# A change to a kernel

A Trainium2 kernel in Tile for eight cores. Each change is traced through the code before it is run; then its result is given, and at the end why.

## The inputs

From the reference program:

~~~python
kernel_name = 'mk_macaron_d1_jaxref_r8_2fffa6'
~~~

The reference program's inputs, by name, type and shape, before any split over the cores:

~~~text
L0_attn_hidden_states: bfloat16 [8, 256, 512]
L0_attn_Wq: bfloat16 [4096, 512]
L0_attn_Wk: bfloat16 [1024, 512]
L0_attn_Wv: bfloat16 [1024, 512]
L0_attn_Wo: bfloat16 [512, 4096]
L0_ffn_router_w: bfloat16 [512, 16]
L0_ffn_router_b: bfloat16 [16]
L0_ffn_router_bias: bfloat16 [16]
L0_ffn_ew1: bfloat16 [16, 512, 128]
L0_ffn_eb1: bfloat16 [16, 128]
L0_ffn_ew2: bfloat16 [16, 512, 128]
L0_ffn_eb2: bfloat16 [16, 128]
L0_ffn_ew3: bfloat16 [16, 128, 512]
L0_ffn_eb3: bfloat16 [16, 512]
L0_ffn_sw1: bfloat16 [512, 256]
L0_ffn_sb1: bfloat16 [256]
L0_ffn_sw2: bfloat16 [512, 256]
L0_ffn_sb2: bfloat16 [256]
L0_ffn_sw3: bfloat16 [256, 512]
L0_ffn_sb3: bfloat16 [512]
~~~

## The kernel

This version passes the check below.

~~~python
import numpy as np
import ml_dtypes
import concourse.tile as tile
import concourse.bass as bass
from concourse import mybir
from concourse.kernels.custom_comms.operand import get_peer_info
from concourse.libnrt import PhysicalAddress, logical_to_physical_core_id
BF = mybir.dt.bfloat16
F32 = mybir.dt.float32
U32 = mybir.dt.uint32
I32 = mybir.dt.int32
ACTF = mybir.ActivationFunctionType
ALU = mybir.AluOpType
AX = mybir.AxisListType
ET = mybir.EngineType
S, E, H, KV, D = 256, 512, 32, 8, 128
NE, INTER, SI = 16, 128, 256
WARM0, WARM1, WARM2, WARM3 = 40, 4, 26, 5
NS = 5
SCALE = 1.0 / float(np.sqrt(D))
NEG = -1e30
WHY = "an index that max_index found in a row of 16"
WHYN = "a count of 16 flags"
def input_shard_spec():
    return {"L0_attn_hidden_states": (("core_a", "core_b", "hbm"), None, None)}
def kernel(tc, ins, outs):
    nc = tc.nc
    out = outs[0]
    x_in = ins["L0_attn_hidden_states"]
    def I(k):
        h = ins["L0_ffn_" + k]
        return h[tuple(slice(None) for _ in h.shape)]
    Wq, Wk, Wv, Wo = (ins["L0_attn_W" + c] for c in "qkvo")
    inv = 1.0 / (10000.0 ** (np.arange(0, D, 2, dtype=np.float32) / D))
    ang = np.arange(S, dtype=np.float32)[None, :] * inv[:, None]
    ang = np.concatenate([ang, ang], 0)
    sgn = np.concatenate([np.ones((64, 1)), -np.ones((64, 1))], 0)
    tabs = np.stack([np.cos(ang), np.sin(ang) * sgn], 1).astype(ml_dtypes.bfloat16)
    tabs_d = nc.inline_tensor(tabs, name="rope_tabs")
    ii = np.arange(128)
    mA = np.where(ii[None, :] >= ii[:, None], 0.0, NEG)
    mB = np.where(ii[None, :] <= ii[:, None], 0.0, NEG)
    eye = np.eye(128)
    io = np.concatenate([np.tile(np.arange(16)[None], (128, 1)), np.arange(128)[:, None], np.full((128, 1), -0.5)], 1)
    cst = np.concatenate([eye, np.ones((128, 16)), 2 * eye, io, 0.5 * eye, 4 * eye], 1).astype(ml_dtypes.bfloat16)
    cst_d = nc.inline_tensor(cst, name="cst_tab")
    msk = np.concatenate([np.tile(mA, 4), np.tile(mB, 4)], 1).astype(ml_dtypes.bfloat16)
    msk_d = nc.inline_tensor(msk, name="msk_tab")
    with (
        tc.sbuf_pool(name="w", bufs=1) as W,
        tc.sbuf_pool(name="a", bufs=1) as A,
        tc.sbuf_pool(name="t", bufs=2) as T,
        tc.psum_pool(name="ps", bufs=4) as PS,
        tc.psum_pool(name="tp", bufs=2) as PT,
        tc.psum_pool(name="acc", bufs=2) as PA,
    ):
        zero = W.tile([128, 128], BF, name="zero")
        nc.vector.memset(zero[:], 0.0)
        tiny = W.tile([128, 1], F32, name="tiny")
        nc.scalar.activation(tiny[:], zero[:, 0:1], ACTF.Exp)
        x = [A.tile([128, E], BF, name=f"x{t}") for t in range(2)]
        for t in range(2):
            nc.sync.dma_start(x[t][:], x_in[0, t * 128:(t + 1) * 128, :])
        cs = W.tile([128, 546], BF, name="cs")
        nc.sync.dma_start(cs[:], cst_d[:])
        ident, ones, ident2, identh, ident4 = cs[:, 0:128], cs[:, 128:144], cs[:, 144:272], cs[:, 290:418], cs[:, 418:546]
        rw = W.tile([128, 4, NE], BF, name="rw")
        nc.sync.dma_start(rw[:], I("router_w").rearrange("(p c) e -> p c e", c=4))
        rbb = W.tile([128, 2, NE], BF, name="rbb")
        nc.sync.dma_start(rbb[:, 0, :], I("router_b")[None, :].broadcast_to([128, NE]))
        nc.sync.dma_start(rbb[:, 1, :], I("router_bias")[None, :].broadcast_to([128, NE]))
        iot = W.tile([128, 18], F32, name="iot")
        nc.gpsimd.tensor_copy(iot[:], cs[:, 272:290])
        iota, iotap = iot[:, 0:16], iot[0:16, 16:17]
        mhalf_t = W.tile([128, 1], F32, name="mhalf")
        nc.vector.memset(mhalf_t[:], -0.5)
        mhalf = mhalf_t[:]
        sb = W.tile([2, 2, 128], BF, name="sb")
        nc.gpsimd.dma_start(sb[:, 0, :], I("sb1").rearrange("(a b) -> a b", b=128))
        nc.gpsimd.dma_start(sb[:, 1, :], I("sb2").rearrange("(a b) -> a b", b=128))
        sw1 = W.tile([128, 4, SI], BF, name="sw1")
        sw2 = W.tile([128, 4, SI], BF, name="sw2")
        sw3 = W.tile([128, 2, E], BF, name="sw3")
        nc.sync.dma_start(sw1[:], I("sw1").rearrange("(p c) i -> p c i", c=4))
        nc.sync.dma_start(sw2[:], I("sw2").rearrange("(p c) i -> p c i", c=4))
        nc.sync.dma_start(sw3[:], I("sw3").rearrange("(k p) e -> p k e", p=128))
        eb = W.tile([16, 2, 128], BF, name="eb")
        nc.sync.dma_start(eb[:, 0, :], I("eb1"))
        nc.sync.dma_start(eb[:, 1, :], I("eb2"))
        b3 = W.tile([17, E], BF, name="b3")
        nc.sync.dma_start(b3[0:16, :], I("eb3"))
        nc.sync.dma_start(b3[16:17, :], I("sb3")[None, :])
        b3x2 = W.tile([17, E], BF, name="b3x2")
        msk_t = W.tile([128, 1024], BF, name="msk")
        mask = [msk_t[:, 0:512], msk_t[:, 512:1024]]
        tabs_t = W.tile([128, 2, S], BF, name="tabs")
        big = W.tile([128, 3, NE, E], BF, name="big")
        bigf = big[:].rearrange("p a b c -> p (a b c)")
        WvT = bigf[:, 0:4096].rearrange("p (c n) -> p c n", c=4)
        WkT = bigf[:, 4096:8192].rearrange("p (c n) -> p c n", c=4)
        WqT = [bigf[:, 8192 + 2048 * g:8192 + 2048 * (g + 1)].rearrange("p (c n) -> p c n", c=4) for g in range(KV)]
        WoT = W.tile([128, KV, 4, E], BF, name="WoT")
        nc.sync.dma_start_transpose(WvT, Wv[:, :])
        def load_attn_weights():
            nc.sync.dma_start_transpose(WkT, Wk[:, :])
            for g in range(KV + 4):
                if g < KV:
                    nc.sync.dma_start_transpose(WqT[g], Wq[g * 512:(g + 1) * 512, :])
                if g == 0:
                    nc.sync.dma_start(tabs_t[:], tabs_d[:])
                    nc.sync.dma_start(msk_t[:], msk_d[:])
                if g >= 4:
                    nc.sync.dma_start_transpose(WoT[:, g - 4], Wo[:, (g - 4) * 512:(g - 3) * 512])
        def psum(shape, dt, name):
            return PS.tile(shape, dt, name=name, tag="ps")
        def warm(n):
            wp = psum([128, 128], F32, "warm")
            for _ in range(n):
                nc.tensor.matmul(wp[:], lhsT=zero[:], rhs=zero[:], start=True, stop=True)
        warm(WARM0)
        sbT = W.tile([128, 4], F32, name="sbT")
        sbh = W.tile([128, 2], F32, name="sbh")
        def shared_bias():
            sb_ps = psum([128, 4], F32, "sb_ps")
            for j in range(2):
                nc.tensor.matmul(sb_ps[:, 2 * j:2 * j + 2], lhsT=sb[:, j, :], rhs=ident[0:2, 0:2], start=True, stop=True)
            nc.vector.tensor_copy(sbT[:], sb_ps[:])
            nc.vector.tensor_scalar(sbh[:], sb_ps[:, 0:2], 0.5, None, ALU.mult)
        def layernorm_steps(src, strided, dst, eps=1e-5, copy=None, on_act=False):
            st = T.tile([128, 6], F32, name="st")
            nc.vector.bn_stats(st[:], src)
            if copy is not None:
                nc.scalar.copy(copy, src)
                src = copy
            if on_act:
                yield
            mv = T.tile([128, 2], F32, name="mv")
            nc.vector.bn_aggr(mv[:], st[:])
            ve = T.tile([128, 1], F32, name="ve")
            nc.vector.tensor_scalar(ve[:], mv[:, 1:2], eps, None, ALU.add)
            yield
            rstd = T.tile([128, 1], F32, name="rstd")
            nc.gpsimd.tensor_tensor(rstd[:], ve[:], mhalf, ALU.pow)
            yield
            xn = T.tile([128, E], BF, name="xn")
            nc.vector.tensor_scalar(xn[:], src, mv[:, 0:1], rstd[:], ALU.subtract, ALU.mult)
            yield
            tp = PT.tile([128, 4, 128], BF, name="tpx", tag="tp")
            for c in range(4):
                src_c = xn[:].rearrange("p (q c) -> p c q", c=4)[:, c, :] if strided else xn[:, c * 128:(c + 1) * 128]
                nc.tensor.transpose(tp[:, c, :], src_c, ident)
            yield
            (nc.scalar.copy if on_act else nc.vector.tensor_copy)(dst, tp[:])
            yield
        class FFN:
            def __init__(self, srcs, tag, resident, copies=None, steps=False):
                self.steps = self.route(srcs, tag, resident, copies or [None] * len(srcs))
                self.hs = [[] for _ in srcs]
                self.acc = [None] * len(srcs)
                if not steps:
                    for _ in self.steps:
                        pass
            def route(self, srcs, tag, resident, copies):
                self.nt, self.tag, self.resident = nt, _, _ = len(srcs), tag, resident
                self.n = n = 128 * nt
                self.xT = A.tile([128, 4, n], BF, name="xT_" + tag)
                self.gT = A.tile([17, n], BF, name="gT_" + tag)
                lns = [layernorm_steps(srcs[t], True, self.xT[:, :, t * 128:(t + 1) * 128], copy=copies[t]) for t in range(nt)]
                for _ in range(5):
                    for ln in lns:
                        next(ln)
                    yield
                lg = psum([128, nt, NE], F32, "lg")
                for t in range(nt):
                    for c in range(4):
                        nc.tensor.matmul(lg[:, t, :], lhsT=self.xT[:, c, t * 128:(t + 1) * 128], rhs=rw[:, c, :],
                                         start=(c == 0), stop=(c == 3))
                yield "logits"
                l = T.tile([128, nt, NE], F32, name="l" + str(nt))
                nc.vector.tensor_tensor(l[:], lg[:], rbb[:, 0:1, :].broadcast_to([128, nt, NE]), ALU.add)
                nm = T.tile([128, nt], F32, name="nm" + str(nt))
                nc.vector.tensor_reduce(nm[:], l[:], axis=AX.X, op=ALU.max, negate=True)
                yield "maxed"
                ex = T.tile([128, nt, NE], F32, name="ex" + str(nt))
                sm = T.tile([128, nt], F32, name="sm" + str(nt))
                for t in range(nt):
                    nc.scalar.activation(ex[:, t, :], l[:, t, :], ACTF.Exp, bias=nm[:, t:t + 1], accum_out=sm[:, t:t + 1])
                yield
                rs = T.tile([128, nt], F32, name="rs" + str(nt))
                nc.vector.reciprocal(rs[:], sm[:])
                sc = T.tile([128, nt, NE], F32, name="sc" + str(nt))
                m8 = T.tile([128, nt, 8], F32, name="m8" + str(nt))
                i8 = T.tile([128, nt, 8], U32, name="i8" + str(nt))
                for t in range(nt):
                    nc.vector.scalar_tensor_tensor(sc[:, t, :], ex[:, t, :], rs[:, t:t + 1], rbb[:, 1, :], ALU.mult, ALU.add)
                for t in range(nt):
                    nc.vector.max(m8[:, t, :], sc[:, t, :])
                for t in range(nt):
                    nc.vector.max_index(i8[:, t, :], m8[:, t, :], sc[:, t, :])
                oh = T.tile([128, nt, 2, NE], BF, name="oh" + str(nt))
                nc.vector.tensor_tensor(oh[:], iota[:, None, None, :].broadcast_to([128, nt, 2, NE]),
                                        i8[:, :, 0:2, None].broadcast_to([128, nt, 2, NE]), ALU.is_equal)
                nz = T.tile([128, nt, NE], BF, name="nz" + str(nt))
                nc.vector.tensor_tensor(nz[:], oh[:, :, 0, :], oh[:, :, 1, :], ALU.add)
                yield
                cn = psum([16, NE], F32, "cn")
                for t in range(nt):
                    nc.tensor.matmul(cn[:], lhsT=ones, rhs=nz[:, t, :], start=(t == 0), stop=(t == nt - 1))
                gab = T.tile([128, nt, 2, NE], F32, name="gab" + str(nt))
                nc.vector.tensor_tensor(gab[:], oh[:], m8[:, :, 0:2, None].broadcast_to([128, nt, 2, NE]), ALU.mult)
                gate = T.tile([128, nt, 17], BF, name="gate" + str(nt))
                nc.gpsimd.memset(gate[:, :, 16:17], 1.0)
                nc.vector.tensor_tensor(gate[:, :, 0:16], gab[:, :, 0, :], gab[:, :, 1, :], ALU.add)
                yield "counted"
                key = T.tile([16, NE], F32, name="key")
                nc.vector.scalar_tensor_tensor(key[:], cn[:], 32.0, iota[0:16, :], ALU.mult, ALU.add)
                self.ixlo = A.tile([16, 8], U32, name="ixlo_" + tag)
                self.idx = idx = A.tile([16, 16], U32, name="idx_" + tag)
                k8 = T.tile([16, 8], F32, name="k8")
                nc.vector.max(k8[:], key[:])
                nc.vector.max_index(self.ixlo[:], k8[:], key[:])
                self.regs = {}
                key2 = T.tile([16, NE], F32, name="key2")
                nc.vector.match_replace(key2[:], k8[:], key[:], -1.0)
                self.nf = T.tile([16, NE], F32, name="nf")
                nact = T.tile([16, 1], F32, name="nact")
                nc.vector.tensor_scalar(self.nf[:], key[:], 31.5, 0.0, ALU.is_gt, ALU.add, accum_out=nact[:])
                k8b = T.tile([16, 8], F32, name="k8b")
                nc.vector.max(k8b[:], key2[:])
                self.ni = A.tile([16, 1], I32, name="ni_" + tag)
                nc.vector.tensor_copy(self.ni[:], nact[:])
                nc.vector.max_index(idx[:, 8:16], k8b[:], key2[:])
                nc.vector.tensor_copy(idx[:, 0:8], self.ixlo[:])
                self.P = A.tile([16, 16], BF, name="P_" + tag)
                nc.vector.tensor_scalar(self.P[:], idx[:], iotap, None, ALU.is_equal)
                yield "ranked"
                gps = PT.tile([17, n], BF, name="gps", tag="tp")
                for t in range(nt):
                    nc.tensor.transpose(gps[:, t * 128:(t + 1) * 128], gate[:, t, :], ident)
                self.G = A.tile([128, NE, n], BF, name="G_" + tag, tag={"f1": "qT", "f20": "G", "f21": "kT"}[tag])
                yield
                bps = psum([128, 2, 16], F32, "bps")
                for j in range(2):
                    nc.tensor.matmul(bps[:, j, :], lhsT=eb[:, j, :], rhs=self.P[:], start=True, stop=True)
                nc.vector.tensor_copy(self.gT[:], gps[:])
                yield
                self.bT = A.tile([128, 2, 16], F32, name="bT_" + tag)
                nc.vector.tensor_copy(self.bT[:], bps[:])
                self.bh = A.tile([128, 16], F32, name="bh_" + tag)
                nc.vector.tensor_scalar(self.bh[:], bps[:, 0, :], 0.5, None, ALU.mult)
                self.w = {}
            def load_regs(self, s0, n):
                _, vals = nc.values_load_multi_w_load_instructions(
                    (self.ixlo if s0 + n <= 8 else self.idx)[0:1, s0:s0 + n], engines=[ET.PE] if self.resident else [ET.SP], min_val=0,
                    max_val=NE - 1, skip_runtime_bounds_check_because=WHY)
                for j, v in enumerate(vals):
                    self.regs[s0 + j] = v
                    if self.resident:
                        self.w[s0 + j] = [big[:, k, bass.ds(v, 1), :].rearrange("p o i -> p (o i)") for k in range(3)]
            def load(self, s, e=None):
                e = self.regs[s] if e is None else e
                w = W.tile([128, 3, E], BF, name=f"slot{s}_{self.tag}", tag=f"sl{s}")
                for j, nm in enumerate(("ew1", "ew2")):
                    nc.sync.dma_start(w[:, j, :].rearrange("p (c i) -> p c i", c=4),
                                  I(nm)[bass.ds(e, 1)].rearrange("o (p c) i -> p (o c) i", c=4))
                self.last_load = nc.sync.dma_start(w[:, 2, :], I("ew3")[bass.ds(e, 1)].rearrange("o p e -> p (o e)"))
                self.w[s] = [w[:, k, :] for k in range(3)]
            def gates(self, s0, ns):
                n = self.n
                per = 512 // n
                for s in range(s0, s0 + ns, per):
                    per = min(per, s0 + ns - s)
                    gp = psum([128, per, n], F32, "gp")
                    for j in range(per):
                        nc.tensor.matmul(gp[:, j, :], lhsT=self.P[:, s + j:s + j + 1].broadcast_to([16, 128]),
                                         rhs=self.gT[0:16, :], start=True, stop=True)
                    nc.scalar.copy(self.G[:, s:s + per, :], gp[:])
            def hidden(self, ts, w1, w2, bh, b1, b2, w3, g, spread=False):
                lo, n = ts[0] * 128, 128 * len(ts)
                hp = psum([128, 2, n], F32, "hp")
                for j, w in enumerate((w1, w2)):
                    for c in range(4):
                        nc.tensor.matmul(hp[:, j, :], lhsT=w(c), rhs=self.xT[:, c, lo:lo + n],
                                         start=(c == 0), stop=(c == 3))
                if not self.resident:
                    s1 = T.tile([128, n], BF, name="s1", bufs=2)
                    nc.scalar.activation(s1[:], hp[:, 0, :], ACTF.Silu, bias=b1)
                    return ts, hp, s1, None, b2, w3, g
                za = T.tile([128, n], F32, name="za", bufs=3)
                nc.scalar.activation(za[:], hp[:, 0, :], ACTF.Identity, bias=b1)
                if g is not None:
                    gz = T.tile([128, n], F32, name="gz", bufs=3)
                    nc.gpsimd.tensor_tensor(gz[:], za[:], g, ALU.mult)
                    za = gz
                th = T.tile([128, n], F32, name="th", bufs=3)
                nc.scalar.activation(th[:], hp[:, 0, :], ACTF.Tanh, bias=bh, scale=0.5)
                if spread:
                    hb = T.tile([128, n], F32, name="hb", bufs=2)
                    nc.scalar.activation(hb[:], hp[:, 1, :], ACTF.Identity, bias=b2)
                    u = T.tile([128, n], F32, name="zz", bufs=2)
                    nc.gpsimd.tensor_tensor(u[:], za[:], hb[:], ALU.mult)
                    return ts, None, u, th, b2, w3, None
                return ts, hp, za, th, b2, w3, None
            def hidden_fin(self, unit):
                ts, hp, ag, th, b2, w3, g = unit
                n = 128 * len(ts)
                if th is not None and hp is None:
                    u = ag
                elif th is not None:
                    u = T.tile([128, n], F32, name="zz", bufs=2)
                    nc.vector.scalar_tensor_tensor(u[:], hp[:, 1, :], b2, ag[:], ALU.add, ALU.mult)
                hh = T.tile([128, n], BF, name="hh", tag="hh" if g is not None else "hhs", bufs=4)
                if th is not None:
                    nc.vector.scalar_tensor_tensor(hh[:], th[:], 1.0, u[:], ALU.add, ALU.mult)
                else:
                    nc.vector.scalar_tensor_tensor(hh[:], hp[:, 1, :], b2, ag[:], ALU.add, ALU.mult)
                if g is not None:
                    hg = T.tile([128, n], BF, name="hg", bufs=5)
                    nc.vector.tensor_tensor(hg[:], hh[:], g, ALU.mult)
                    hh = hg
                for j, t in enumerate(ts):
                    self.hs[t].append((hh[:, j * 128:(j + 1) * 128], w3))
            def down(self, t, stop=False):
                for k, (hh, w3) in enumerate(self.hs[t]):
                    nc.tensor.matmul(self.acc[t][:], lhsT=hh, rhs=w3, start=False,
                                     stop=stop and k == len(self.hs[t]) - 1)
                self.hs[t] = []
            def shared(self, ts, k):
                for t in ts:
                    if self.acc[t] is None:
                        self.acc[t] = PA.tile([128, E], F32, name="facc", tag="acc")
                return self.hidden(ts, lambda c: sw1[:, c, k * 128:(k + 1) * 128], lambda c: sw2[:, c, k * 128:(k + 1) * 128],
                                   sbh[:, k:k + 1], sbT[:, k:k + 1], sbT[:, 2 + k:3 + k], sw3[:, k, :], None)
            def slot(self, ts, s, spread=False):
                w = self.w[s]
                return self.hidden(ts, lambda c: w[0][:, c * 128:(c + 1) * 128], lambda c: w[1][:, c * 128:(c + 1) * 128],
                                   self.bh[:, s:s + 1], self.bT[:, 0, s:s + 1], self.bT[:, 1, s:s + 1], w[2],
                                   self.G[:, s, ts[0] * 128:(ts[-1] + 1) * 128], spread)
            def any_slot(self, i):
                Ps = T.tile([16, 1], BF, name="Ps")
                nc.vector.tensor_copy(Ps[:], self.P[:, bass.ds(i, 1)])
                bs = T.tile([128, 3], F32, name="bs")
                for j in range(2):
                    nc.vector.tensor_copy(bs[:, j:j + 1], self.bT[:, j, bass.ds(i, 1)])
                nc.vector.tensor_copy(bs[:, 2:3], self.bh[:, bass.ds(i, 1)])
                ix = T.tile([1, 1], U32, name="ix")
                nc.vector.tensor_copy(ix[:], self.idx[0:1, bass.ds(i, 1)])
                e = nc.values_load(ix[0:1, 0:1], engines=[ET.PE] if self.resident else [ET.SP], min_val=0,
                                   max_val=NE - 1, skip_runtime_bounds_check_because=WHY)
                if self.resident:
                    w = [big[:, k, bass.ds(e, 1), :].rearrange("p o i -> p (o i)") for k in range(3)]
                else:
                    self.load("x", e)
                    w = self.w["x"]
                n = self.n
                gp = psum([128, n], F32, "gp")
                nc.tensor.matmul(gp[:], lhsT=Ps[:].broadcast_to([16, 128]), rhs=self.gT[0:16, :], start=True, stop=True)
                g = T.tile([128, n], BF, name="g1")
                nc.scalar.copy(g[:], gp[:])
                ts = list(range(self.nt))
                self.hidden_fin(self.hidden(
                    ts, lambda c: w[0][:, c * 128:(c + 1) * 128], lambda c: w[1][:, c * 128:(c + 1) * 128],
                    bs[:, 2:3], bs[:, 0:1], bs[:, 1:2], w[2], g[:]))
                for t in ts:
                    self.down(t)
            def bias3(self, t, stop=False):
                nc.tensor.matmul(self.acc[t][:], lhsT=self.gT[:, t * 128:(t + 1) * 128], rhs=(b3x2 if self.resident else b3)[:],
                                 start=False, stop=stop)
        x2 = [A.tile([128, E], BF, name=f"x2_{t}") for t in range(2)]
        def rest(fs, ni):
            n_act = nc.values_load(ni[0:1, 0:1], min_val=0, max_val=NE, skip_runtime_bounds_check_because=WHYN)
            with tc.If(n_act > NS):
                for f in fs:
                    held, f.hs = f.hs, [[] for _ in f.hs]
                    if f.resident:
                        f.load_regs(NS, 2)
                    f.gates(NS, 2)
                    for s in range(NS, NS + 2):
                        f.hidden_fin(f.slot(list(range(f.nt)), s))
                        for t in range(f.nt):
                            f.down(t)
                    f.hs = held
                with tc.If(n_act > NS + 2):
                    with tc.For_i(NS + 2, n_act, 1) as i:
                        for f in fs:
                            held, f.hs = f.hs, [[] for _ in f.hs]
                            f.any_slot(i)
                            f.hs = held
        f1 = FFN([x[0][:], x[1][:]], "f1", False, steps=True)
        def f1_route():
            for k, mark in enumerate(f1.steps):
                if k == 2:
                    shared_bias()
                if mark == "logits":
                    sh0 = f1.shared([0, 1], 0)
                    warm(14)
                if mark == "counted":
                    sh1 = f1.shared([0, 1], 1)
                    warm(4)
                if mark == "ranked":
                    f1.hidden_fin(sh0)
            f1.hidden_fin(sh1)
            for t in range(2):
                nc.tensor.matmul(f1.acc[t][:], lhsT=ident2, rhs=x[t][:], start=True, stop=False)
        with tc.manual_schedule(engines={ET.PE, ET.DVE}):
            f1_route()
        f1.load_regs(0, NS + 2)
        for s in range(NS + 2):
            f1.load(s)
        with tc.issue_after(f1.last_load.ins):
            load_attn_weights()
        rest([f1], f1.ni)
        xaT = A.tile([128, 4, S], BF, name="xaT")
        with tc.manual_schedule(engines={ET.PE, ET.DVE}):
            f1.gates(0, NS)
            for t in range(2):
                f1.down(t)
                f1.bias3(t)
            units = []
            for s in range(NS):
                if s < 1:
                    warm(WARM1)
                units.append(f1.slot([0, 1], s))
                if s > 0:
                    for t in range(2):
                        f1.down(t)
                    f1.hidden_fin(units[s - 1])
            for t in range(2):
                f1.down(t)
            f1.hidden_fin(units[-1])
            warm(8)
            for t in range(2):
                f1.down(t, stop=True)
            ln0, ln1 = (layernorm_steps(f1.acc[t][:], False, xaT[:, :, t * 128:(t + 1) * 128], 4e-5, x2[t][:], True)
                        for t in range(2))
            next(ln0)
            next(ln0)
            next(ln0)
            next(ln1)
            next(ln0)
            next(ln1)
            next(ln1)
            warm(WARM2)
            next(ln0)
            next(ln0)
            next(ln1)
            next(ln1)
            next(ln1)
        v = A.tile([128, 2, KV * D], BF, name="v")
        def v_proj(t, n):
            pv = psum([128, 512], F32, "pv")
            for c in range(4):
                nc.tensor.matmul(pv[:], lhsT=xaT[:, c, t * 128:(t + 1) * 128], rhs=WvT[:, c, n * 512:(n + 1) * 512],
                                 start=(c == 0), stop=(c == 3))
            nc.scalar.copy(v[:, t, n * 512:(n + 1) * 512], pv[:])
            yield
        cosb = tabs_t[:, 0:1, :].broadcast_to([128, 2, S])
        sinb = tabs_t[:, 1:2, :].broadcast_to([128, 2, S])
        def proj_rope(w, dst, scale, split=1, add_eng=nc.gpsimd):
            pq = psum([128, 2, S], F32, "pq")
            n = S if split == 1 else 128
            for t in range(split):
                for j in range(2):
                    for c in range(4):
                        nc.tensor.matmul(pq[:, j, t * n:(t + 1) * n], lhsT=w[:, c, j * 128:(j + 1) * 128],
                                         rhs=xaT[:, c, t * n:(t + 1) * n], start=(c == 0), stop=(c == 3))
            raw = T.tile([128, 2, S], BF, name="raw", bufs=5)
            nc.scalar.activation(raw[:], pq[:], ACTF.Copy, scale=scale)
            yield
            qc = T.tile([128, 2, S], BF, name="qc", bufs=3)
            nc.vector.tensor_tensor(qc[:], raw[:], cosb, ALU.mult)
            qs = T.tile([128, 2, S], BF, name="qs", bufs=3)
            nc.vector.tensor_tensor(qs[0:64], raw[64:128], sinb[64:128], ALU.mult)
            nc.vector.tensor_tensor(qs[64:128], raw[0:64], sinb[0:64], ALU.mult)
            add_eng.tensor_tensor(dst, qc[:], qs[:], ALU.add)
        kT = A.tile([128, KV, S], BF, name="kT")
        qT = A.tile([128, H, S], BF, name="qT")
        oacc = {}
        x3 = [A.tile([128, E], BF, name=f"x3_{t}") for t in range(2)]
        def k_proj(j, **kw):
            return proj_rope(WkT[:, :, j * 256:(j + 1) * 256], kT[:, 2 * j:2 * j + 2, :], 1.0, 2, **kw)
        def q_proj(g, j, **kw):
            return proj_rope(WqT[g][:, :, j * 256:(j + 1) * 256], qT[:, g * 4 + 2 * j:g * 4 + 2 * j + 2, :], SCALE, **kw)
        def all_of(*gens):
            for gen in gens:
                for _ in gen:
                    pass
        seq = [(g, 0) for g in range(KV)] + [(g, 1) for g in range(KV)]
        N = len(seq)
        sps, nms, prs, pns, pts, ats = {}, {}, {}, {}, {}, {}
        v_at = {0: (1, 0), 1: (1, 1), 3: (0, 0), 4: (0, 1)}
        def scores(i):
            g, b = seq[i]
            qs_, ks_ = b * 128, (1 - b) * 128
            sps[i] = sp = psum([128, 4, 128], F32, "sp")
            nc.tensor.matmul(sp[:].rearrange("p h q -> p (h q)"), lhsT=ident, rhs=mask[b], start=True, stop=True)
            for h in range(4):
                nc.tensor.matmul(sp[:, h, :], lhsT=qT[:, g * 4 + h, qs_:qs_ + 128], rhs=kT[:, g, ks_:ks_ + 128],
                                 start=False, stop=True, skip_group_check=True)
        def rowmax(i):
            nms[i] = nmx = T.tile([128, 4], F32, name="nmx", bufs=4)
            nc.vector.tensor_reduce(nmx[:], sps[i][:], axis=AX.X, op=ALU.max, negate=True)
        def expo(i):
            sp = sps.pop(i)
            nmx = nms.pop(i)
            p = T.tile([128, 4, 128], BF, name="p", bufs=3)
            sums = T.tile([128, 4], F32, name="sums", bufs=4)
            for h in range(4):
                nc.scalar.activation(p[:, h, :], sp[:, h, :], ACTF.Exp, bias=nmx[:, h:h + 1],
                                     accum_out=sums[:, h:h + 1])
            prs[i] = p, sums
        def norm(i):
            p, sums = prs.pop(i)
            rec = T.tile([128, 4], F32, name="rec", bufs=4)
            nc.vector.reciprocal(rec[:], sums[:])
            pns[i] = pn = T.tile([128, 4, 128], BF, name="pn", bufs=3)
            for h in (3, 0, 1, 2):
                (nc.gpsimd if seq[i][1] == 1 and h == 3 else nc.vector).tensor_scalar(pn[:, h, :], p[:, h, :], rec[:, h:h + 1], None, ALU.mult)
        def transp(i):
            pn = pns.pop(i)
            pT_ps = PT.tile([128, 4, 128], BF, name="pT_ps", tag="tp")
            for h in (0, 1, 2, 3):
                nc.tensor.transpose(pT_ps[:, h, :], pn[:, h, :], ident)
            pts[i] = pT = T.tile([128, 512], BF, name="pT", bufs=3)
            nc.scalar.copy(pT[:], pT_ps[:].rearrange("p h q -> p (h q)"))
        def av(i):
            g, b = seq[i]
            ps = PT.tile([128, 4, 128], F32, name="av", tag="tp")
            nc.tensor.matmul(ps[:].rearrange("p h q -> p (h q)"), lhsT=v[:, 1 - b, g * 128:(g + 1) * 128], rhs=pts.pop(i)[:],
                             start=True, stop=True)
            ats[i] = aT = T.tile([128, 4, 128], BF, name="aT", bufs=4)
            if b == 0:
                nc.scalar.copy(aT[:], ps[:])
            else:
                nc.vector.tensor_copy(aT[:], ps[:])
        def wo(i):
            g, b = seq[i]
            aT = ats.pop(i)
            if g == 0:
                oacc[b] = PA.tile([128, E], F32, name="oacc", tag="acc")
                nc.tensor.matmul(oacc[b][:], lhsT=identh, rhs=x2[b][:], start=True, stop=False)
            for h in range(4):
                nc.tensor.matmul(oacc[b][:], lhsT=aT[:, h, :], rhs=WoT[:, g, h, :],
                                 start=False, stop=(g == KV - 1 and h == 3))
        def experts(k):
            nm = ("ew1", "ew2", "ew3")[k]
            for e0 in range(0, NE, 4):
                if k < 2:
                    nc.sync.dma_start(big[:, k, e0:e0 + 4, :].rearrange("p e (c i) -> p e c i", c=4),
                                      I(nm)[e0:e0 + 4].rearrange("e (p c) i -> p e c i", c=4))
                else:
                    nc.sync.dma_start(big[:, k, e0:e0 + 4, :], I(nm)[e0:e0 + 4].rearrange("e p n -> p e n"))
        all_of(k_proj(0, add_eng=nc.vector), q_proj(0, 0, add_eng=nc.vector), q_proj(0, 1), k_proj(1), q_proj(1, 0), q_proj(1, 1),
               k_proj(2), q_proj(2, 0), q_proj(2, 1), k_proj(3))
        f2 = []
        old = []
        units = []
        route_at = {(KV + 4, 1), (KV + 4, 2), (KV + 5, 0), (KV + 5, 1), (KV + 5, 2), (KV + 6, 0), (KV + 6, 1),
                    (KV + 6, 2), (KV + 7, 1), (KV + 8, 0), (KV + 8, 1), (KV + 9, 0), (KV + 9, 1), (KV + 9, 2)}
        def route_step(i, j):
            if (i, j) == (KV + 4, 1):
                f2.append(FFN([oacc[0][:]], "f20", True, [x3[0][:]], steps=True))
            if (i, j) in route_at:
                next(f2[0].steps, None)
        def unit(k):
            units.append(f2[0].shared([0], k) if k < 2 else f2[0].slot([0], k - 2, True))
        def fin(k):
            f2[0].hidden_fin(units[k])
        def ffn_jobs(i):
            f20 = f2[0]
            if i == N + 2:
                wo(N - 2)
                all_of(f20.steps)
                f20.load_regs(0, NS)
                f20.gates(0, NS)
                unit(0)
                wo(N - 1)
        with tc.manual_schedule(engines={ET.PE, ET.Activation, ET.DVE, ET.Pool}):
            for i in range(N + 3):
                gens = []
                if i in v_at:
                    gens.append(v_proj(*v_at[i]))
                if i + 3 < KV:
                    gens += [q_proj(i + 3, 0), q_proj(i + 3, 1)]
                if i < N:
                    scores(i)
                    rowmax(i)
                    expo(i)
                if 0 <= i - 1 < N:
                    norm(i - 1)
                all_of(*old)
                for gen in gens[:1]:
                    next(gen)
                route_step(i, 0)
                if 0 <= i - 5 < N:
                    wo(i - 5)
                if 0 <= i - 2 < N:
                    transp(i - 2)
                route_step(i, 1)
                for gen in gens[1:]:
                    next(gen)
                old = gens
                if 0 <= i - 3 < N:
                    av(i - 3)
                route_step(i, 2)
                if i == KV:
                    nc.vector.tensor_scalar(b3x2[:], b3[:], 2.0, None, ALU.mult)
                if i > N:
                    ffn_jobs(i)
                if i in (2, 5, 7):
                    experts({2: 1, 5: 0, 7: 2}[i])
            f20, f21 = f2[0], FFN([oacc[1][:]], "f21", True, [x3[1][:]], steps=True)
            f2.append(f21)
            def chain():
                next(f21.steps, None)
            chain()
            chain()
            nc.tensor.matmul(f20.acc[0][:], lhsT=ident4, rhs=x3[0][:], start=True, stop=False)
            unit(1)
            fin(0)
            unit(2)
            chain()
            chain()
            fin(1)
            unit(3)
            chain()
            f20.down(0)
            chain()
            fin(2)
            unit(4)
            chain()
            chain()
            fin(3)
            f20.down(0)
            unit(5)
            chain()
            v0 = f21.shared([0], 0)
            nc.tensor.matmul(f21.acc[0][:], lhsT=ident4, rhs=x3[1][:], start=True, stop=False)
            chain()
            unit(6)
            fin(4)
            f20.down(0)
            chain()
            chain()
            v1 = f21.shared([0], 1)
            fin(5)
            f21.hidden_fin(v0)
            chain()
            chain()
            f20.down(0)
            f21.down(0)
            fin(6)
            f21.gates(0, NS)
            warm(WARM3)
            f21.hidden_fin(v1)
            f21.bias3(0)
            f20.down(0)
            f21.down(0)
            warm(WARM3)
            all_of(f21.steps)
            f21.load_regs(0, NS)
        mine = [A.tile([128, E], BF, name=f"mine{t}") for t in range(2)]
        every = [WoT[:, 2 * t:2 * t + 2].rearrange("p g h e -> p (g h) e") for t in range(2)]
        nimax = A.tile([16, 1], I32, name="nimax")
        nc.vector.tensor_tensor(nimax[:], f2[0].ni[:], f2[1].ni[:], ALU.max)
        rest(f2, nimax)
        with tc.collective(replica_groups=[list(range(8))], shared_outs=every, sems=4) as cc:
            def routes(arm):
                rank = arm.logical % 8
                pas = [PhysicalAddress.from_phys(logical_to_physical_core_id(arm.logical - rank + r, arm.node_id_4),
                                                 node_id=arm.node_id_4) for r in range(8)]
                return rank, [get_peer_info(pa, pas[0]) for pa in pas]
            def send(t):
                for arm in tc.SwitchCoreId([ET.Pool]):
                    rank, peers = routes(arm)
                    if rank:
                        to = peers[rank]
                        cc.remote_dma(every[t][:, rank], mine[t][:], remote_sem=cc.sems[2 * t + rank // 4], pid=to.peer_pid,
                                      routing_id=to.peer_routing_id, dma_engine_mask=to.peer_dma_mask)
                    elif t == 0:
                        cc.wait_entry_barrier(synchronizes=[every[0]])
            def store():
                for arm in tc.SwitchCoreId([ET.Pool, ET.SP]):
                    rank, peers = routes(arm)
                    if rank == 0:
                        for t in range(2):
                            nc.sync.dma_start(out[0, t * 128:(t + 1) * 128, :], mine[t][:])
                            for k, (a, b) in enumerate(((1, 4), (4, 8))):
                                cc.wait_inc(cc.sems[2 * t + k], sum(bin(p.peer_dma_mask).count("1") for p in peers[a:b]),
                                            acquire=[every[t][:, a:b]])
                                nc.sync.dma_start(out[a:b, t * 128:(t + 1) * 128, :].rearrange("r p e -> p r e"),
                                                  every[t][:, a:b])
            with tc.manual_schedule(engines={ET.PE, ET.Activation, ET.DVE}):
                units = []
                for s in range(NS):
                    units.append(f21.slot([0], s))
                    if s == 0:
                        f20.bias3(0, True)
                        nc.scalar.activation(mine[0][:], f20.acc[0][:], ACTF.Copy, scale=0.25)
                        send(0)
                    f21.down(0)
                    if s > 0:
                        f21.hidden_fin(units[s - 1])
                f21.hidden_fin(units[-1])
                f21.down(0, stop=True)
                nc.scalar.activation(mine[1][:], f21.acc[0][:], ACTF.Copy, scale=0.25)
            send(1)
            store()
~~~

## The check

Each version is built for the chip and then run in the instruction-level simulator with its race detector on. The run must end, and the outputs must be finite and agree with the reference within bounds. A version can fail by a data race, a semaphore race, a deadlock, NaN or inf, wrong values, a read of memory that it has not written, or a refusal by the build. The simulator fills memory that was never written with NaN and refuses most reads of bytes that still belong to an earlier tile. Tile gives a tile its slot at its first write; tiles of one tag take their slots in the order in which the code first writes them, while other ready work may be reordered; a deadlock over slots is found when the kernel is built.

## Change 1, to the kernel above

~~~diff
--- before.py
+++ after.py
@@ -16,6 +16,7 @@
 S, E, H, KV, D = 256, 512, 32, 8, 128
 NE, INTER, SI = 16, 128, 256
 WARM0, WARM1, WARM2, WARM3 = 40, 4, 26, 5
+DM = 6
 NS = 5
 SCALE = 1.0 / float(np.sqrt(D))
 NEG = -1e30
@@ -493,20 +494,26 @@
             g, b = seq[i]
             qs_, ks_ = b * 128, (1 - b) * 128
             sps[i] = sp = psum([128, 4, 128], F32, "sp")
-            nc.tensor.matmul(sp[:].rearrange("p h q -> p (h q)"), lhsT=ident, rhs=mask[b], start=True, stop=True)
+            if i < DM:
+                nc.tensor.matmul(sp[:].rearrange("p h q -> p (h q)"), lhsT=ident, rhs=mask[b], start=True, stop=True)
             for h in range(4):
                 nc.tensor.matmul(sp[:, h, :], lhsT=qT[:, g * 4 + h, qs_:qs_ + 128], rhs=kT[:, g, ks_:ks_ + 128],
-                                 start=False, stop=True, skip_group_check=True)
+                                 start=i >= DM, stop=True, skip_group_check=True)
         def rowmax(i):
             nms[i] = nmx = T.tile([128, 4], F32, name="nmx", bufs=4)
-            nc.vector.tensor_reduce(nmx[:], sps[i][:], axis=AX.X, op=ALU.max, negate=True)
+            if i < DM:
+                nc.vector.tensor_reduce(nmx[:], sps[i][:], axis=AX.X, op=ALU.max, negate=True)
+            else:
+                for h in range(4):
+                    nc.vector.tensor_tensor_reduce(sps[i][:, h, :], sps[i][:, h, :], mask[seq[i][1]][:, 0:128], -1.0, 3e38,
+                                                   ALU.add, ALU.min, nmx[:, h:h + 1])
         def expo(i):
             sp = sps.pop(i)
             nmx = nms.pop(i)
             p = T.tile([128, 4, 128], BF, name="p", bufs=3)
             sums = T.tile([128, 4], F32, name="sums", bufs=4)
             for h in range(4):
-                nc.scalar.activation(p[:, h, :], sp[:, h, :], ACTF.Exp, bias=nmx[:, h:h + 1],
+                nc.scalar.activation(p[:, h, :], sp[:, h, :], ACTF.Exp, bias=nmx[:, h:h + 1], scale=1.0 if i < DM else -1.0,
                                      accum_out=sums[:, h:h + 1])
             prs[i] = p, sums
         def norm(i):
@@ -514,8 +521,8 @@
             rec = T.tile([128, 4], F32, name="rec", bufs=4)
             nc.vector.reciprocal(rec[:], sums[:])
             pns[i] = pn = T.tile([128, 4, 128], BF, name="pn", bufs=3)
-            for h in (3, 0, 1, 2):
-                (nc.gpsimd if seq[i][1] == 1 and h == 3 else nc.vector).tensor_scalar(pn[:, h, :], p[:, h, :], rec[:, h:h + 1], None, ALU.mult)
+            for h in (2, 3, 0, 1):
+                (nc.gpsimd if i >= KV and h >= 2 else nc.vector).tensor_scalar(pn[:, h, :], p[:, h, :], rec[:, h:h + 1], None, ALU.mult)
         def transp(i):
             pn = pns.pop(i)
             pT_ps = PT.tile([128, 4, 128], BF, name="pT_ps", tag="tp")
@@ -529,7 +536,7 @@
             nc.tensor.matmul(ps[:].rearrange("p h q -> p (h q)"), lhsT=v[:, 1 - b, g * 128:(g + 1) * 128], rhs=pts.pop(i)[:],
                              start=True, stop=True)
             ats[i] = aT = T.tile([128, 4, 128], BF, name="aT", bufs=4)
-            if b == 0:
+            if i < 3:
                 nc.scalar.copy(aT[:], ps[:])
             else:
                 nc.vector.tensor_copy(aT[:], ps[:])
@@ -555,10 +562,10 @@
         f2 = []
         old = []
         units = []
-        route_at = {(KV + 4, 1), (KV + 4, 2), (KV + 5, 0), (KV + 5, 1), (KV + 5, 2), (KV + 6, 0), (KV + 6, 1),
-                    (KV + 6, 2), (KV + 7, 1), (KV + 8, 0), (KV + 8, 1), (KV + 9, 0), (KV + 9, 1), (KV + 9, 2)}
+        route_at = {(KV + 5, 1), (KV + 5, 2), (KV + 6, 0), (KV + 6, 2), (KV + 7, 0), (KV + 7, 1), (KV + 7, 2),
+                    (KV + 8, 0), (KV + 8, 1), (KV + 9, 1), (KV + 9, 2), (KV + 10, 0), (KV + 10, 1)}
         def route_step(i, j):
-            if (i, j) == (KV + 4, 1):
+            if (i, j) == (KV + 5, 1):
                 f2.append(FFN([oacc[0][:]], "f20", True, [x3[0][:]], steps=True))
             if (i, j) in route_at:
                 next(f2[0].steps, None)
@@ -642,22 +649,10 @@
             f20.down(0)
             chain()
             chain()
+            chain()
+            chain()
             v1 = f21.shared([0], 1)
-            fin(5)
-            f21.hidden_fin(v0)
-            chain()
-            chain()
-            f20.down(0)
-            f21.down(0)
-            fin(6)
-            f21.gates(0, NS)
             warm(WARM3)
-            f21.hidden_fin(v1)
-            f21.bias3(0)
-            f20.down(0)
-            f21.down(0)
-            warm(WARM3)
-            all_of(f21.steps)
             f21.load_regs(0, NS)
         mine = [A.tile([128, E], BF, name=f"mine{t}") for t in range(2)]
         every = [WoT[:, 2 * t:2 * t + 2].rearrange("p g h e -> p (g h) e") for t in range(2)]
@@ -691,17 +686,31 @@
                                 nc.sync.dma_start(out[a:b, t * 128:(t + 1) * 128, :].rearrange("r p e -> p r e"),
                                                   every[t][:, a:b])
             with tc.manual_schedule(engines={ET.PE, ET.Activation, ET.DVE}):
-                units = []
+                jobs = [lambda: fin(5), lambda: f21.hidden_fin(v0), lambda: fin(6), lambda: f21.hidden_fin(v1)]
+                units2 = []
+                f21.bias3(0)
                 for s in range(NS):
-                    units.append(f21.slot([0], s))
+                    units2.append(f21.slot([0], s))
                     if s == 0:
+                        f21.gates(0, NS)
+                        jobs[0]()
+                        jobs[1]()
+                    if s == 1:
+                        jobs[2]()
+                        f20.down(0)
+                        f21.down(0)
+                        f21.hidden_fin(units2[0])
+                        jobs[3]()
+                    if s == 2:
+                        f20.down(0)
                         f20.bias3(0, True)
                         nc.scalar.activation(mine[0][:], f20.acc[0][:], ACTF.Copy, scale=0.25)
                         send(0)
-                    f21.down(0)
-                    if s > 0:
-                        f21.hidden_fin(units[s - 1])
-                f21.hidden_fin(units[-1])
+                    if s >= 2:
+                        f21.down(0)
+                        f21.hidden_fin(units2[s - 1])
+                f21.down(0)
+                f21.hidden_fin(units2[-1])
                 f21.down(0, stop=True)
                 nc.scalar.activation(mine[1][:], f21.acc[0][:], ACTF.Copy, scale=0.25)
             send(1)
~~~

### Trace

**Step 1. Hunks, in order.**
- `DM = 6`: a new constant.
- `scores`: for `i >= 6` the mask matmul goes, and the four head matmuls get `start=True`. Touches the `sp` bank (tag `ps`).
- `rowmax`: for `i >= 6`, four `tensor_tensor_reduce` calls, in place on `sps[i][:, h, :]`, with the mask as second input and `nmx` as result.
- `expo`: `scale=-1.0` for `i >= 6`.
- `norm`: for `i >= 8`, heads 2 and 3 go to Pool.
- `av`: the ACT copy is used only for `i < 3`.
- `route_at`: 13 entries starting at `(KV + 5, 1)`.
- Tail of the main block: two more `chain()` calls before `v1`. Gone from there are `fin(5)`, `hidden_fin(v0)`, `fin(6)`, `f21.gates(0, NS)`, `hidden_fin(v1)`, `f21.bias3(0)`, some downs and `all_of(f21.steps)`.
- Collective block: the removed work reappears as `jobs`, interleaved with the slots; `units2` replaces `units`.

**Step 2. Scores without the mask matmul.** Is the sum right when four `start=True` matmuls share a bank? Each one clears the bank's written bits but not its data, as the Trainium skill's PSUM page states, and overwrites its own 128 columns. No head accumulates afterwards, so head 0's data survives head 3's clear. All 512 columns get written. This closes.

**Step 3. The row maximum and exponent.** At `i = 6`, `b = 0`, the mask is `msk_t[:, 0:128]`, which equals `mA`; at `i = 8`, `b = 1`, it is `msk_t[:, 512:640]`, which equals `mB`. Read as (in0 + in1) times -1 and then a minimum starting from 3e38, the tile becomes -(s + m) and `nmx` becomes -max(s + m). A masked entry is about 1e30, below 3e38. `expo` then forms exp(-1 · (-(s + m)) - max), which is the intended value. Operands are one PSUM and one SBUF input with a 4-byte PSUM output, which is legal. The argument order of this call is not printed; this reading is the one that makes the code consistent.

**Step 4. Pool and copies.** `pn`, `p` and `rec` are all SBUF tiles, so Pool may work on heads 2 and 3. `av` reads its PSUM tile on ACT or DVE; both are allowed. These close.

**Step 5. The f20 route.** A full route needs 14 `next` calls: five layernorm yields, "logits", "maxed", one after `ex`, one after `nz`, "counted", "ranked", one after `G`, one after the `gT` copy, then the end that sets `bT`, `bh` and `self.w`. Thirteen entries run from `i = 13` to `i = 18`. `ffn_jobs(18)` then runs `all_of(f20.steps)` before `load_regs`, which completes it. The source `oacc[0]` gets its last matmul in `wo(7)` at `i = 12`, before `(13, 1)`. This closes.

**Step 6. The f21 route.** `all_of(f21.steps)` is gone; do the chains suffice? Counting: 2 at the start, 4 after `unit(2)`, 5 after `unit(3)`, 6 after the down, 8 after `unit(4)`, 9 after `unit(5)`, 10 after the `ident4` matmul, 12 after `unit(6)`, and the two added make 14. `bT`, `bh` and `self.w` therefore exist when `f21.load_regs(0, NS)` runs.

**Step 7. What is still unfinished when `rest(f2, nimax)` is written?** The main block now ends with `v1 = f21.shared([0], 1)`, a warm and `load_regs`. Pending units are unit 5 and unit 6 (both `spread=True`), `v0` and `v1`. Their finishers, `jobs[0]` to `jobs[3]`, are written in the collective block, after `rest`.

**Step 8. Slots of `th`.** The line is `th = T.tile([128, n], F32, name="th", bufs=3)`. The last writes of this tag in code order are unit 4, unit 5, `v0`, unit 6, `v1`. `fin(4)` is written right after `unit(6)` and frees unit 4's tile. Unit 5, `v0` and unit 6 then hold all three slots. `v1`'s Tanh needs a fourth tile. A slot comes back only after `hh` has read `th` in `fin(5)`, `hidden_fin(v0)` or `fin(6)`. Previously `fin(5)` and `hidden_fin(v0)` followed `v1` at once, in the same block; now all of them come after `rest`.

**Step 9. Can `fin(5)` be moved ahead of `rest`?** `fin(5)` first writes a tile of tag `hhs`, since its `g` is `None`. Inside `rest`, each `f.hidden_fin(f.slot(...))` on a resident FFN also gets `None` for `g`, so it too first writes `hhs` tiles, earlier in code order. Tiles of one tag are first written in that order, so `fin(5)` must come after them. Those `hhs` writes read `rest`'s own `th`, whose first write is ordered behind `v1`'s. The circle is: `v1`'s `th` waits for a finisher, the finisher for `rest`'s `hhs`, and that for `rest`'s `th`, hence for `v1`'s `th`. The `tc.If` is also a discrete unit, so nothing inside it can mix with the later finishers.

**Step 10. A second circle, in `zz`.** Unit 5 and unit 6 each hold a `zz` tile (`bufs=2`) until `fin(5)` and `fin(6)`. In `rest`, `hidden_fin` with `hp` present makes `u = T.tile([128, n], F32, name="zz", bufs=2)`, a third. It needs a slot that only work after `rest` frees. The same deadlock arises independently of `th`.

**Step 11. Remaining places.** In PSUM, `v0` and `v1` hold two of the four `ps` slots across `rest`; its `gp` and `hp` fit in the other two. `za` holds two of three, leaving one free. In the collective block `f20.bias3(0, True)` follows the last `f20.down(0)`, which carries units 5 and 6, so f20's sum would be complete. `f21.gates` precedes `jobs[0]` and the first finisher, while `slot(0)` already traces a gz product from `self.G` one line earlier: with `f21.slot([0], 0)` written before `f21.gates(0, NS)`, slot 0's `gz` reads gate columns that this call has not yet written. For a run that got so far, that would be a read of stale or unwritten bytes.

**Step 12. Weighing.** Two faults stand. The slot circle over `th`, doubled by `zz`, does not depend on routing data or on the schedule, and slot allocation happens while the kernel is built. The early read of `self.G` would matter only later, in simulation. The forecast is that the build stops on a slot deadlock between the pending units and `rest`.

Verdict before the run: it deadlocks (chance of passing: 3 in 100).

### Result

The version deadlocked.

~~~text
concourse.bass_interp.DeadlockException: Deadlock detected!
Tile th_2065 (needed by I-2066, InstActivation from kernel.py::297) is waiting for a slot of tag 'th' (without tag= or offset=, a tile's tag is its name) of pool 't' (bufs=3); all of that tag's slots are held by th_1961, th_1991, th_2014.
If the tiles on a line above must be live at the same time, raise bufs= for their tag or give some of them another tag.
Core 0, ins I-2096, BassTileConditionalBlock from kernel.py::373 deadlocked waiting for instruction I-2066, InstActivation from kernel.py::297 to start in instruction I-2096
Core 0, ins I-2283, InstMatmult from kernel.py::368 deadlocked waiting for instruction I-2194, InstMatmult from kernel.py::326 to start in instruction I-2283
Core 0, ins I-2283, InstMatmult from kernel.py::368 deadlocked waiting for instruction I-2277, InstMatmult from kernel.py::326 to start in instruction I-2283
Core 0, ins I-2285, InstMatmult from kernel.py::284 deadlocked waiting for instruction I-2283, InstMatmult from kernel.py::368 to start in instruction I-2285
Core 0, ins I-2285, InstMatmult from kernel.py::284 deadlocked waiting for instruction I-2176, InstMatmult from kernel.py::284 to start in instruction I-2285
Core 0, ins I-2285, InstMatmult from kernel.py::284 deadlocked waiting for instruction I-2259, InstMatmult from kernel.py::284 to start in instruction I-2285
Core 0, ins I-2287, InstMatmult from kernel.py::284 deadlocked waiting for instruction I-2176, InstMatmult from 
~~~

## Trying a fix

Steps 8 to 10 found this: th_1961, th_1991 and th_2014 fill `bufs=3`, likely unit 5, `v0` and unit 6; th_2065 is likely `v1`'s, and block I-2096 waits for I-2066. Finishing units 5 and 6 before `rest` frees `th` and `zz`. Step 11's gate read needs the gates first.

~~~diff
--- before.py
+++ after.py
@@ -653,4 +653,6 @@
             chain()
             v1 = f21.shared([0], 1)
+            fin(5)
+            fin(6)
             warm(WARM3)
             f21.load_regs(0, NS)
@@ -687,19 +689,17 @@
                                                   every[t][:, a:b])
             with tc.manual_schedule(engines={ET.PE, ET.Activation, ET.DVE}):
-                jobs = [lambda: fin(5), lambda: f21.hidden_fin(v0), lambda: fin(6), lambda: f21.hidden_fin(v1)]
+                jobs = [lambda: f21.hidden_fin(v0), lambda: f21.hidden_fin(v1)]
                 units2 = []
                 f21.bias3(0)
+                f21.gates(0, NS)
                 for s in range(NS):
                     units2.append(f21.slot([0], s))
                     if s == 0:
-                        f21.gates(0, NS)
                         jobs[0]()
-                        jobs[1]()
                     if s == 1:
-                        jobs[2]()
                         f20.down(0)
                         f21.down(0)
                         f21.hidden_fin(units2[0])
-                        jobs[3]()
+                        jobs[1]()
                     if s == 2:
                         f20.down(0)
~~~

Across `rest` only `v0` and `v1` now hold `th`; `zz` is free, and `hhs` holds two of four. In the collective block slot 0 takes the third `th`, then `v0` is finished before slot 1. PSUM holds at most four `ps` tiles. No space is added. The remaining risk is a fault that the build stop hid, chiefly in the `tensor_tensor_reduce` reading or a cross-engine order. Chance of passing: 80 in 100.

The patched version deadlocked.

~~~text
concourse.bass_interp.DeadlockException: Deadlock detected!
Tile gp_2106 (needed by I-2100, BassTileConditionalBlock from kernel.py::373) is waiting for a slot of tag 'ps' of pool 'ps' (bufs=4); only 2 of that tag's slots are held (by hp_1980, hp_2054), but this control-flow block can't start until as many are free as its body uses.
If the tiles on a line above must be live at the same time, raise bufs= for their tag or give some of them another tag.
Core 0, ins I-2287, InstMatmult from kernel.py::368 deadlocked waiting for instruction I-2198, InstMatmult from kernel.py::326 to start in instruction I-2287
Core 0, ins I-2287, InstMatmult from kernel.py::368 deadlocked waiting for instruction I-2281, InstMatmult from kernel.py::326 to start in instruction I-2287
[cut]
~~~

### A second try, on top of the first

The first fault is gone: no `th` line is printed before the cut. The patch fell short, because it left `v0` and `v1` pending across `rest`. The message now names tag `ps`: hp_1980 and hp_2054, likely the `hp` tiles of `v0` and `v1`, hold 2 of 4 slots, and block I-2100 starts only when as many are free as its body uses, so more than the two left. Step 11 counted a single `gp` and `hp`, not that rule. A repair can hand both `hp` tiles back before `rest`, with both `hidden_fin` calls there. All four finishers would then fill the `hhs` tag (`bufs=4`), which the block also writes; their downs must therefore precede it too, leaving no such slot held. Raising `bufs` on `ps` is no cure: pools ps, tp and acc already use 4 + 2 + 2 = 8 banks.

~~~diff
--- before.py
+++ after.py
@@ -654,6 +654,12 @@
             v1 = f21.shared([0], 1)
             fin(5)
+            f21.hidden_fin(v0)
+            f20.down(0)
+            f21.down(0)
             fin(6)
+            f21.hidden_fin(v1)
             warm(WARM3)
+            f20.down(0)
+            f21.down(0)
             f21.load_regs(0, NS)
         mine = [A.tile([128, E], BF, name=f"mine{t}") for t in range(2)]
@@ -689,5 +695,4 @@
                                                   every[t][:, a:b])
             with tc.manual_schedule(engines={ET.PE, ET.Activation, ET.DVE}):
-                jobs = [lambda: f21.hidden_fin(v0), lambda: f21.hidden_fin(v1)]
                 units2 = []
                 f21.bias3(0)
@@ -695,13 +700,7 @@
                 for s in range(NS):
                     units2.append(f21.slot([0], s))
-                    if s == 0:
-                        jobs[0]()
                     if s == 1:
-                        f20.down(0)
-                        f21.down(0)
                         f21.hidden_fin(units2[0])
-                        jobs[1]()
                     if s == 2:
-                        f20.down(0)
                         f20.bias3(0, True)
                         nc.scalar.activation(mine[0][:], f20.acc[0][:], ACTF.Copy, scale=0.25)
~~~

No `hp`, `th`, `zz` or `hhs` tile is now pending at `rest`, as in the passing kernel, so the block finds all four `ps` slots free. The later bias, gates and slot pipeline stay where the change put them, with gates ahead of slot 0. At most two units are pending there. What remains is that `G_f21` is first written inside the block, as `G_f1` is, and the untested `tensor_tensor_reduce` values. Chance of passing: 84 in 100.

The patched version passed the check.

The run confirms that the build no longer stops and the outputs agree; it was not run on a chip. It cures both slot faults, but gives up deferring the four finishers and their downs past `rest`. That each had to move is not proven. The gate hunk was not tested alone. The first try's "PSUM holds at most four `ps` tiles" missed what the block needs free at its start.

## Why change 1 failed

A tile waits until a slot of its tag is free. The conditional block waits for that tile's writer. The first message gives both waits. By the code, the finishers cannot pass the block: they and the block's body both first write tiles of tag `hhs`, and tiles of one tag are first written in code order. Before the change, `fin(5)` and `f21.hidden_fin(v0)` followed `v1` directly, and the other two finishers also preceded `rest`.

The first try's run gives a second rule, as the message puts it for tag `ps`: this control-flow block can't start until as many of that tag's slots are free as its body uses, even if some are free. A pending shared unit keeps its `hp` tile until `hidden_fin` reads it, so two pending units left the block too few `ps` slots. Before the change both were finished, and their products consumed by downs, when `rest` was reached.

The build stops while the instructions are being ordered, so no program exists and nothing reaches a chip.

The trace in hindsight. Steps 8 and 9 decided the first fault.

Step 11 is false in at least two places. It says that the block's `gp` and `hp` "fit in the other two" slots; the first try's run shows that two free `ps` slots are too few for the block to start. It also says "the last `f20.down(0)`, which carries units 5 and 6": the call at `s == 1`, after `fin(5)` and `fin(6)`, carries both, and the one at `s == 2` finds `hs` empty.

Step 10's `zz` circle recounts correctly but was not run alone; the patched version lacks it, since units 5 and 6 are finished before `rest`. The early read of `self.G` in step 11 also stands in the code, not run; the patched version calls `f21.gates(0, NS)` before the slots. Step 3 rested on a guessed argument order; those lines stay in the patched version, which passes, so the simulator bears the reading out.

To carry over. When finishers move past a conditional block, count per tag the tiles still held when that block is reached. The slots left of `bufs` must cover what the block's body first writes, up to `bufs` (here all four of `ps`), and no first write before or inside it may need a slot that only those finishers free.
